# A change to a kernel

A Trainium2 kernel in Tile for eight cores. Each change is traced through the code before it is run; then its result is given, and at the end why.

## The inputs

From the reference program:

~~~python
kernel_name = 'mk_recurrent_d2_jaxref_r8_2f5461'
~~~

The reference program's inputs, by name, type and shape, before any split over the cores:

~~~text
L0_attn_hidden_states: bfloat16 [1, 2048, 128]
L0_attn_norm_weight: bfloat16 [128]
L0_attn_Lambda_re: bfloat16 [32]
L0_attn_Lambda_im: bfloat16 [32]
L0_attn_log_step: bfloat16 [32]
L0_attn_B_re: bfloat16 [32, 128]
L0_attn_B_im: bfloat16 [32, 128]
L0_attn_C_re: bfloat16 [128, 32]
L0_attn_C_im: bfloat16 [128, 32]
L0_attn_D: bfloat16 [128]
L0_ffn_w_gate: bfloat16 [352, 128]
L0_ffn_w_up: bfloat16 [352, 128]
L0_ffn_w_down: bfloat16 [128, 352]
L1_attn_w_attn: bfloat16 [128, 384]
L1_attn_b_attn: bfloat16 [384]
L1_attn_w_proj: bfloat16 [128, 128]
L1_attn_b_proj: bfloat16 [128]
L1_ffn_Wg: bfloat16 [128, 8]
L1_ffn_bg: bfloat16 [8]
L1_ffn_W1: bfloat16 [8, 128, 512]
L1_ffn_b1: bfloat16 [8, 512]
L1_ffn_W2: bfloat16 [8, 512, 128]
L1_ffn_b2: bfloat16 [8, 128]
~~~

## The kernel

This version passes the check below.

~~~python
import math
import ml_dtypes
import numpy as np
import concourse.bass as bass
from concourse import mybir
F32 = mybir.dt.float32
BF = mybir.dt.bfloat16
I32 = mybir.dt.int32
U16 = mybir.dt.uint16
A = mybir.AluOpType
AF = mybir.ActivationFunctionType
AX = mybir.AxisListType
G8 = [list(range(8))]
MAGIC = 12582912.0
NEG = -1.0e30
def input_shard_spec():
    ax = ("core_a", "core_b", "hbm")
    return {
        "L0_attn_hidden_states": (None, ax, None),
        "L0_ffn_w_gate": (ax, None),
        "L0_ffn_w_up": (ax, None),
        "L0_ffn_w_down": (ax, None),
    }
def _consts():
    ident = np.eye(128, dtype=np.float32)
    off = np.zeros((128, 1), np.float32)
    off[:64] = 0.25
    m1 = np.zeros((128, 128), np.float32)
    m2 = np.zeros((128, 128), np.float32)
    rep = np.zeros((128, 128), np.float32)
    s1re = np.zeros((128, 128), np.float32)
    s1im = np.zeros((128, 128), np.float32)
    s2re = np.zeros((128, 128), np.float32)
    s2im = np.zeros((128, 128), np.float32)
    for m in range(128):
        mm = m % 64
        m1[mm, m] = 1.0
        p = m % 32
        rep[p, m] = 1.0
        if mm < 32:
            m2[mm + 32, m] = -1.0
            s1re[p, m] = 1.0
            s2im[p, m] = 1.0
        else:
            m2[mm - 32, m] = 1.0
            s1im[p, m] = 1.0
            s2re[p, m] = -1.0
    loneg = np.zeros((128, 1), np.float32)
    for r in range(128):
        a, rr = r // 32 % 2, r % 32
        if a == 0 and 8 <= rr < 16:
            loneg[r] = -1.0
        if a == 1 and 16 <= rr < 24:
            loneg[r] = -1.0
    rank8 = np.tile((8 - np.arange(8, dtype=np.float32))[None], (128, 1))
    f = np.concatenate([ident, loneg, rank8], axis=1)
    sel = np.concatenate([m1, m2, s1re, s1im, s2re, s2im], axis=1)[0:64]
    iota = np.arange(256, dtype=np.float32)[None]
    identb = np.eye(128, dtype=np.float32)
    tok = np.arange(256) % 128 // 32
    brhs = np.zeros((9, 256), np.float32)
    brhs[0] = 1.0
    bcon = np.zeros((9, 8, 128), np.float32)
    for r in range(4):
        brhs[1 + r] = tok == r
        brhs[5 + r] = tok > r
        for hh in range(2):
            bcon[1 + r, :, hh * 64 + 25 + r] = 1.0
            bcon[5 + r, :, hh * 64 + 32 + 25 + r] = NEG
    for hh in range(2):
        bcon[0, :, hh * 64 + 32 + 24] = 1.0
    bc9 = np.concatenate([bcon.reshape(9, 1024), brhs], axis=1).astype(ml_dtypes.bfloat16)
    er = np.zeros((128, 4 * 128), np.float32)
    tri = np.zeros((128, 32), np.float32)
    trt = np.zeros((128, 32), np.float32)
    k = np.arange(32)
    for row in list(range(32, 64)) + list(range(96, 128)):
        rr = row % 32
        for r in range(4):
            er[row, r * 128 + 32 * r + rr] = 1.0
        tri[row] = np.where(k > rr, NEG, 0.0)
        trt[row] = np.where(rr > k, NEG, 0.0)
    b = np.concatenate([identb, er, tri, trt], axis=1).astype(ml_dtypes.bfloat16)
    pid = np.zeros((8, 32), np.float32)
    for i in range(8):
        for j in range(8):
            pid[i, j] = 256.0 * max(i - 1 - j, 0)
            pid[i, 16 + j] = 1.0 if j < i else 0.0
            pid[i, 24 + j] = 256.0 * (i - j) if j < i else 0.0
        pid[i, 8] = 1.0
    return f, sel, iota, b, bc9, pid
def kernel(tc, ins, outs):
    nc = tc.nc
    V, S, P, PE, SY = nc.vector, nc.scalar, nc.gpsimd, nc.tensor, nc.sync
    f_np, sel_np, iota_np, b_np, bc9_np, pid_np = _consts()
    f_d = nc.inline_tensor(f_np, name="cst_f")
    sel_d = nc.inline_tensor(sel_np, name="cst_sel")
    iota_d = nc.inline_tensor(iota_np, name="cst_iota")
    b_d = nc.inline_tensor(b_np, name="cst_b")
    bc9_d = nc.inline_tensor(bc9_np, name="cst_b9")
    pid_d = nc.inline_tensor(pid_np, name="cst_pid")
    NF, NB = f_np.shape[1], b_np.shape[1]
    sb_cm = tc.sbuf_pool(name="sb", bufs=1)
    sb = sb_cm.__enter__()
    def T(shape, dt, name):
        return sb.tile(shape, dt, name=name, tag=name)
    def bc(ap, shape):
        return ap.to_broadcast(shape)
    col = lambda ap: ap[:].rearrange("(p o) -> p o", o=1)
    row = lambda ap: ap[:].rearrange("(o f) -> o f", o=1)
    pid = SY.partition_id()
    S.preload_act_table_set("natural_log_exp_and_others")
    xb = T([128, 2, 128], BF, "xb")
    SY.dma_start(out=xb[:], in_=ins["L0_attn_hidden_states"][0].rearrange("(t p) h -> p t h", p=128))
    wq_in = T([88, 192], BF, "wq_in")
    S.dma_start(out=wq_in[0:44, 0:128], in_=ins["L0_ffn_w_gate"][:, :])
    S.dma_start(out=wq_in[44:88, 0:128], in_=ins["L0_ffn_w_up"][:, :])
    S.dma_start(out=wq_in[:, 128:192], in_=ins["L0_ffn_w_down"][:, :].flatten().rearrange("(p f) -> p f", f=64))
    par = T([128, 3], BF, "par")
    for c, nm in enumerate(["L0_attn_log_step", "L0_attn_Lambda_re", "L0_attn_Lambda_im"]):
        src = ins[nm][:].rearrange("(o p f) -> o p f", o=1, f=1).to_broadcast([4, 32, 1])
        SY.dma_start(out=par[:, c:c + 1], in_=src)
    pidt = T([128, 32], F32, "pidt")
    SY.dma_start(out=pidt[:], in_=pid_d[bass.ds(pid, 1), :].to_broadcast([128, 32]))
    iota = T([128, 256], F32, "iota")
    SY.dma_start(out=iota[:], in_=iota_d[:, :].to_broadcast([128, 256]))
    cf = T([128, NF], F32, "cf")
    SY.dma_start(out=cf[:], in_=f_d[:, :])
    bri = T([32, 2, 128], BF, "bri")
    P.dma_start(out=bri[:, 0, :], in_=ins["L0_attn_B_re"][:, :])
    P.dma_start(out=bri[:, 1, :], in_=ins["L0_attn_B_im"][:, :])
    cri = T([128, 2, 32], BF, "cri")
    P.dma_start(out=cri[:, 0, :], in_=ins["L0_attn_C_re"][:, :])
    P.dma_start(out=cri[:, 1, :], in_=ins["L0_attn_C_im"][:, :])
    dn = T([128, 2], BF, "dn")
    P.dma_start(out=dn[:, 0:1], in_=col(ins["L0_attn_D"]))
    P.dma_start(out=dn[:, 1:2], in_=col(ins["L0_attn_norm_weight"]))
    sel = T([64, 6 * 128], F32, "sel")
    SY.dma_start(out=sel[:], in_=sel_d[:, :])
    m1, m2, s1re, s1im, s2re, s2im = (sel[:, i * 128:(i + 1) * 128] for i in range(6))
    wat = T([128, 384], BF, "wat")
    SY.dma_start(out=wat[:], in_=ins["L1_attn_w_attn"][:, :])
    NZ = 1024 + 256 + 128 + 8 + 128 + 128 + 512 + 256
    zrow = T([128, NZ], BF, "zrow")
    V.memset(zrow[:], 0.0)
    bsel = zrow[:, 0:1024].rearrange("p (s r) -> p s r", s=8)
    ones = zrow[:, 1024:1280]
    o_ = 1280
    bv = zrow[:, o_:o_ + 128]
    bg = zrow[:, o_ + 128:o_ + 136]
    bpj = zrow[:, o_ + 136:o_ + 264]
    b2p = zrow[:, o_ + 264:o_ + 392]
    b1p = zrow[:, o_ + 392:o_ + 904]
    ohT = zrow[:, o_ + 904:o_ + 1160]
    SY.dma_start(out=zrow[0:9, 0:1280], in_=bc9_d[:, :])
    bat = T([1, 384], BF, "bat")
    SY.dma_start(out=bat[:], in_=row(ins["L1_attn_b_attn"]))
    cb = T([128, NB], BF, "cb")
    SY.dma_start(out=cb[:], in_=b_d[:, :])
    SY.dma_start(out=bg[0:1, :], in_=row(ins["L1_ffn_bg"]))
    SY.dma_start(out=bpj[0:1, :], in_=row(ins["L1_attn_b_proj"]))
    b2r = T([8, 128], BF, "b2r")
    SY.dma_start(out=b2r[:], in_=ins["L1_ffn_b2"][:, :])
    SY.dma_start(out=b1p[0:8, :], in_=ins["L1_ffn_b1"][:, :])
    wgt = T([128, 8], BF, "wgt")
    SY.dma_start(out=wgt[:], in_=ins["L1_ffn_Wg"][:, :])
    wpj = T([128, 128], BF, "wpj")
    SY.dma_start(out=wpj[:], in_=ins["L1_attn_w_proj"][:, :])
    W1 = T([128, 8, 512], BF, "W1")
    W2 = T([128, 4, 8, 128], BF, "W2")
    ident, loneg, rank8 = cf[:, 0:128], cf[:, 128:129], cf[:, 129:137]
    identb = cb[:, 0:128]
    er = cb[:, 128:640].rearrange("p (r q) -> p r q", r=4)
    tri, trt = cb[:, 640:672], cb[:, 672:704]
    eps = T([128, 4], F32, "eps")
    V.memset(eps[:, 0:1], 1e-5)
    V.memset(eps[:, 1:2], 1e-11)
    QK1 = T([128, 2, 8, 256], BF, "QK1")
    QK2 = T([128, 2, 8, 256], BF, "QK2")
    for q_ in (QK1, QK2):
        P.memset(q_[:], 0.0)
    Vt = T([128, 16, 18], BF, "Vt")
    V.memset(Vt[:], 1.0)
    wsel = T([128, 8, 128], BF, "wsel")
    V.memset(wsel[:], 0.0)
    ps_cm = tc.psum_pool(name="ps0", bufs=1)
    ps = ps_cm.__enter__()
    def PT(shape, dt, tag, bufs):
        return ps.tile(shape, dt, name=tag, tag=tag, bufs=bufs)
    TP = lambda dt=F32: PT([128, 512], dt, "tp", 2)
    GU = lambda: PT([128, 512], F32, "gu", 4)
    def quant(src, npart, nblk, name, shrink, floor, out, last=V):
        n = nblk * 16
        am = T([npart, nblk], F32, name + "am")
        sc = T([npart, nblk], F32, name + "sc")
        rs = T([npart, nblk], F32, name + "rs")
        t = T([npart, n], F32, name + "t")
        p_ = T([npart, n], F32, name + "p")
        a_ = T([npart, n], F32, name + "a")
        b_ = T([npart, n], BF, name + "b")
        QM = 6291456.0
        s3 = src.rearrange("p (b k) -> p b k", k=16)
        V.tensor_reduce(am[:], s3, AX.X, A.max, apply_absolute_value=True)
        V.tensor_scalar(sc[:], am[:], 1.0 / 6.0, floor, A.mult, A.max)
        V.reciprocal(rs[:], sc[:])
        if shrink != 1.0:
            V.tensor_scalar(rs[:], rs[:], shrink, None, A.mult)
        rb = bc(rs[:].unsqueeze(2), [npart, nblk, 16])
        scb = bc(sc[:].unsqueeze(2), [npart, nblk, 16])
        t3 = t[:].rearrange("p (b k) -> p b k", k=16)
        V.tensor_tensor(t3, s3, rb, A.mult)
        V.tensor_scalar(p_[:].bitcast(I32), t[:].bitcast(I32), 0x7F800000, None, A.bitwise_and)
        V.tensor_scalar(p_[:], p_[:], 1.0, None, A.max)
        V.scalar_tensor_tensor(a_[:], p_[:], QM, t[:], A.mult, A.add)
        V.scalar_tensor_tensor(b_[:], p_[:], -QM, a_[:], A.mult, A.add)
        last.tensor_tensor(out.rearrange("p (b k) -> p b k", k=16), b_[:].rearrange("p (b k) -> p b k", k=16), scb, A.mult)
    st = T([128, 2, 6], F32, "st")
    mv = T([128, 2, 2], F32, "mv")
    for t in range(2):
        V.bn_stats(st[:, t, :], xb[:, t, :])
        V.bn_aggr(mv[:, t, :], st[:, t, :])
    le = T([128, 2, 2], F32, "le")
    S.activation(le[:, 0, :], mv[:, :, 1], AF.Ln, bias=eps[:, 0:1])
    S.activation(le[:, 1, :], mv[:, :, 1], AF.Ln, bias=eps[:, 1:2], scale=1.0 + 1e-6)
    S.activation(le[:], le[:], AF.Exp, scale=-0.5)
    xn = T([128, 2, 128], F32, "xn")
    un = T([128, 2, 128], F32, "un")
    for t in range(2):
        V.tensor_scalar(xn[:, t, :], xb[:, t, :], mv[:, t, 0:1], le[:, 0, t:t + 1], A.subtract, A.mult)
        V.tensor_scalar(un[:, t, :], xb[:, t, :], mv[:, t, 0:1], le[:, 1, t:t + 1], A.subtract, A.mult)
    sp = T([128, 8], F32, "sp")
    dt_, rho, th, lr, li = (sp[:, i:i + 1] for i in range(5))
    S.activation(dt_, par[:, 0:1], AF.Exp)
    V.tensor_copy(sp[:, 3:5], par[:, 1:3])
    V.tensor_tensor(rho, lr, dt_, A.mult)
    V.tensor_scalar(th, li, dt_, 1.0 / (2 * math.pi), A.mult, A.mult)
    wm = T([128, 9], F32, "wm")
    S.activation(wm[:], pidt[:, 0:9], AF.Exp, scale=rho)
    S.preload_act_table_set("silu_and_others")
    ph = T([128, 2, 264], F32, "ph")
    kk = T([128, 2, 264], F32, "kk")
    trig = T([128, 2, 264], F32, "trig")
    for c, off in enumerate((0.25, 0.0)):
        V.tensor_scalar(ph[:, c, 0:256], iota[:], th, off, A.mult, A.add)
        V.tensor_scalar(ph[:, c, 256:264], pidt[:, 24:32], th, off, A.mult, A.add)
    V.tensor_scalar(kk[:], ph[:], MAGIC, -MAGIC, A.add, A.add)
    V.tensor_tensor(ph[:], ph[:], kk[:], A.subtract)
    S.activation(trig[:], ph[:], AF.Sin, scale=2 * math.pi)
    COS, SIN = trig[:, 0, 0:256], trig[:, 1, 0:256]
    ZTt = T([128, 256], F32, "ZTt")
    P.tensor_copy(ZTt[0:64], trig[0:64, 0, 0:256])
    P.tensor_copy(ZTt[64:128], trig[64:128, 1, 0:256])
    ZT = ZTt[:]
    rr = wm[:, 8:9]
    P.tensor_tensor(wm[:, 0:8], wm[:, 0:8], pidt[:, 16:24], A.mult)
    wre = T([128, 8], F32, "wre")
    wim = T([128, 8], F32, "wim")
    P.tensor_tensor(wre[:], wm[:, 0:8], trig[:, 0, 256:264], A.mult)
    P.tensor_tensor(wim[:], wm[:, 0:8], trig[:, 1, 256:264], A.mult)
    lb = T([32, 16], F32, "lb")
    lre, lim, n2, cre, cim, q0, q1, lri, lii = (lb[:, i:i + 1] for i in range(9))
    lr3, li3 = sp[0:32, 3:4], sp[0:32, 4:5]
    V.tensor_tensor(q0, lr3, lr3, A.mult)
    V.scalar_tensor_tensor(n2, li3, li3, q0, A.mult, A.add)
    V.reciprocal(n2, n2)
    V.tensor_scalar(lb[:, 7:9], sp[0:32, 3:5], n2, None, A.mult)
    V.tensor_scalar(lre, COS[0:32, 1:2], rr[0:32], -1.0, A.mult, A.add)
    V.tensor_scalar(lim, SIN[0:32, 1:2], rr[0:32], None, A.mult)
    V.tensor_tensor(q0, lre, lri, A.mult)
    V.tensor_tensor(q1, lre, lii, A.mult)
    V.scalar_tensor_tensor(cre, lim, lii, q0, A.mult, A.add)
    V.scalar_tensor_tensor(cim, lim, lri, q1, A.mult, A.subtract)
    bb = T([32, 2, 128], F32, "bb")
    b0 = T([32, 2, 128], F32, "b0")
    V.tensor_scalar(b0[:, 0, :], bri[:, 1, :], cim, None, A.mult)
    V.tensor_scalar(b0[:, 1, :], bri[:, 0, :], cim, None, A.mult)
    V.scalar_tensor_tensor(bb[:, 0, :], bri[:, 0, :], cre, b0[:, 0, :], A.mult, A.subtract)
    V.scalar_tensor_tensor(bb[:, 1, :], bri[:, 1, :], cre, b0[:, 1, :], A.mult, A.add)
    pb = TP()
    PE.matmul(pb[:, 0:128], bb[:, 0, :], s1re[0:32, :], start=True, stop=False)
    PE.matmul(pb[:, 0:128], bb[:, 1, :], s1im[0:32, :], start=False, stop=True)
    PE.matmul(pb[:, 128:256], bb[:, 0, :], s2re[0:32, :], start=True, stop=False)
    PE.matmul(pb[:, 128:256], bb[:, 1, :], s2im[0:32, :], start=False, stop=True)
    dnf = T([128, 3], F32, "dnf")
    P.tensor_copy(dnf[:, 0:2], dn[:])
    P.tensor_tensor(dnf[:, 2:3], dnf[:, 0:1], dnf[:, 1:2], A.mult)
    BT = T([128, 256], F32, "BT")
    S.mul(BT[:], pb[:, 0:256], dnf[:, 1:2])
    dgD = T([128, 128], F32, "dgD")
    P.tensor_scalar(dgD[:], ident, dnf[:, 2:3], 1.0, A.mult, A.mult)
    ct = T([128, 128], F32, "ct")
    P.tensor_scalar(ct[:, 0:32], cri[:, 0, :], 2.0, 0.0, A.mult, A.add)
    P.tensor_scalar(ct[:, 32:64], cri[:, 1, :], -2.0, 0.0, A.mult, A.add)
    P.tensor_scalar(ct[:, 64:96], cri[:, 1, :], -2.0, 0.0, A.mult, A.add)
    P.tensor_scalar(ct[:, 96:128], cri[:, 0, :], -2.0, 0.0, A.mult, A.add)
    pct = TP()
    PE.transpose(pct[:, 0:128], ct[:], ident)
    Cw = T([128, 128], F32, "Cw")
    S.copy(Cw[:], pct[:, 0:128])
    for a in range(2):
        for hh in range(2):
            dst = wsel[:, :, hh * 64 + a * 32:hh * 64 + a * 32 + 24].rearrange("p s (r d) -> p s r d", r=3)
            src = wat[:, a * 128:(a + 1) * 128].rearrange("p (s h d) -> p s h d", h=2, d=8)[:, :, hh, :]
            dstb = bsel[0:1, :, hh * 64 + a * 32:hh * 64 + a * 32 + 24].rearrange("p s (r d) -> p s r d", r=3)
            srcb = bat[:, a * 128:(a + 1) * 128].rearrange("p (s h d) -> p s h d", h=2, d=8)[:, :, hh, :]
            P.tensor_copy(dst, bc(src.unsqueeze(2), [128, 8, 3, 8]))
            P.tensor_copy(dstb, bc(srcb.unsqueeze(2), [1, 8, 3, 8]))
    P.tensor_copy(bv[0:1, :], bat[:, 256:384])
    P.tensor_scalar(b2p[0:8, :], b2r[:], 2.0, 0.0, A.mult, A.add)
    SY.dma_start(out=W1[:], in_=ins["L1_ffn_W1"].rearrange("e k f -> k e f"))
    for c in range(4):
        SY.dma_start(out=W2[:, c], in_=ins["L1_ffn_W2"][:, c * 128:(c + 1) * 128, :].rearrange("e k d -> k e d"))
    wdq = T([88, 192], F32, "wdq")
    quant(wq_in[:], 88, 12, "qw", 1.0 - 2.0 ** -14, 1e-12, wdq[:])
    pw = TP()
    PE.transpose(pw[:, 0:88], wdq[:, 0:128], ident[0:88, 0:88])
    wT = T([128, 88], F32, "wT")
    S.copy(wT[:], pw[:, 0:88])
    wgu = T([128, 8, 88], F32, "wgu")
    wd_d = nc.dram_tensor("wd_gather", [8, 88 * 64], F32)
    with tc.collective(replica_groups=G8, shared_outs=[wgu[:], wd_d[:, :]], sems=1) as cc:
        n = cc.remote_dma_broadcast_einops(wgu[:], wT[:], remote_sem=cc.sems[0], repeat="R p f -> S p R f")
        n += cc.remote_dma_broadcast_einops(
            wd_d[:, :].rearrange("r (p f) -> r p f", f=64), wdq[:, 128:192], remote_sem=cc.sems[0], repeat="R p f -> S R p f")
        cc.wait_inc(cc.sems[0], n, acquire=[wgu[:], wd_d[:, :]])
    wdn = T([128, 352], F32, "wdn")
    SY.dma_start(out=wdn[:], in_=wd_d[:, :].flatten().rearrange("(h n) -> h n", n=352))
    xq = T([128, 256], F32, "xq")
    quant(xn[:].rearrange("p t h -> p (t h)"), 128, 16, "qx", 1.0, 1e-12, xq[:])
    xqT = T([128, 256], F32, "xqT")
    unT = T([128, 256], F32, "unT")
    pu = TP()
    for t in range(2):
        PE.transpose(pu[:, t * 128:(t + 1) * 128], un[:, t, :], ident)
    S.copy(unT[:], pu[:, 0:256])
    px = TP()
    for t in range(2):
        PE.transpose(px[:, t * 128:(t + 1) * 128], xq[:, t * 128:(t + 1) * 128], ident)
    S.copy(xqT[:], px[:, 0:256])
    p12 = PT([128, 512], F32, "p12", 1)
    PE.matmul(p12[:, 0:256], BT[:, 0:128], unT[:], start=True, stop=True)
    PE.matmul(p12[:, 256:512], BT[:, 128:256], unT[:], start=True, stop=True)
    v1 = T([128, 256], F32, "v1")
    v2 = T([128, 256], F32, "v2")
    V.tensor_tensor(v1[:], p12[:, 0:256], COS, A.mult)
    V.tensor_tensor(v2[:], p12[:, 256:512], SIN, A.mult)
    V.tensor_tensor(v1[:], v1[:], v2[:], A.add)
    z = T([128, 256], F32, "z")
    rb256 = bc(rr, [128, 256])
    V.tensor_tensor_scan(z[:], rb256, v1[:], 0.0, A.mult, A.add)
    zl = T([64, 1], F32, "zl")
    V.tensor_copy(zl[:], z[0:64, 255:256])
    zg = T([64, 8], F32, "zg")
    with tc.collective(replica_groups=G8, shared_outs=[zg[:]], sems=1) as cc:
        n = cc.remote_dma_broadcast_einops(zg[:], zl[:], remote_sem=cc.sems[0], repeat="R p f -> S p (R f)")
        cc.wait_inc(cc.sems[0], n, acquire=[zg[:]])
    pq = T([64, 2], F32, "pq")
    junk = T([64, 16], F32, "junk")
    V.scalar_tensor_tensor(junk[:, 0:8], zg[:], 1.0, wre[0:64, :], A.mult, A.mult, accum_out=pq[:, 0:1])
    V.scalar_tensor_tensor(junk[:, 8:16], zg[:], 1.0, wim[0:64, :], A.mult, A.mult, accum_out=pq[:, 1:2])
    pzi = TP()
    PE.matmul(pzi[:, 0:1], m1[0:64, :], pq[:, 0:1], start=True, stop=False)
    PE.matmul(pzi[:, 0:1], m2[0:64, :], pq[:, 1:2], start=False, stop=True)
    zi = T([128, 1], F32, "zi")
    V.tensor_copy(zi[:], pzi[:, 0:1])
    V.tensor_tensor_scan(z[:], rb256, v1[:], zi[:], A.mult, A.add)
    zr = T([128, 256], F32, "zr")
    V.tensor_tensor(zr[:], z[:], ZT, A.mult)
    pss = PT([128, 2, 128], F32, "pss", 1)
    for t in range(2):
        PE.matmul(pss[:, t, :], unT[:, t * 128:(t + 1) * 128], dgD[:], start=True, stop=False)
        PE.matmul(pss[:, t, :], zr[:, t * 128:(t + 1) * 128], Cw[:], start=False, stop=True)
    wdT = T([128, 3, 128], F32, "wdT")
    for c in range(3):
        w = 128 if c < 2 else 96
        pd = TP()
        PE.transpose(pd[0:w, 0:128], wdn[:, c * 128:c * 128 + w], ident)
        S.copy(wdT[0:w, c, :], pd[0:w, 0:128])
    hq = T([128, 2, 352], F32, "hq")
    hqT = T([128, 3, 256], F32, "hqT")
    pdn = []
    for t in range(2):
        pg, pup = GU(), GU()
        PE.matmul(pg[:, 0:352].rearrange("p (r c) -> p r c", r=8), xqT[:, t * 128:(t + 1) * 128], wgu[:, :, 0:44], start=True, stop=True)
        PE.matmul(pup[:, 0:352].rearrange("p (r c) -> p r c", r=8), xqT[:, t * 128:(t + 1) * 128], wgu[:, :, 44:88], start=True, stop=True)
        sg = T([128, 352], F32, f"sg{t}")
        hh = T([128, 352], F32, f"hh{t}")
        S.activation(sg[:], pg[:, 0:352], AF.Silu)
        V.tensor_tensor(hh[:], sg[:], pup[:, 0:352], A.mult)
        quant(hh[:], 128, 22, f"qh{t}", 1.0, 1e-12, hq[:, t, :], last=P if t == 0 else V)
    for t in range(2):
        for c in range(3):
            w = 128 if c < 2 else 96
            ph_ = TP()
            PE.transpose(ph_[0:w, 0:128], hq[:, t, c * 128:c * 128 + w], ident)
            S.copy(hqT[0:w, c, t * 128:(t + 1) * 128], ph_[0:w, 0:128])
    gd = T([128, 2, 128], F32, "gd")
    x2 = T([128, 2, 128], F32, "x2")
    s0 = T([128, 2, 128], F32, "s0")
    for t in range(2):
        pdw = GU()
        for c in range(3):
            w = 128 if c < 2 else 96
            PE.matmul(pdw[:, 0:128], hqT[0:w, c, t * 128:(t + 1) * 128], wdT[0:w, c, :], start=(c == 0), stop=(c == 2))
        S.activation(gd[:, t, :], pdw[:, 0:128], AF.Silu)
        V.tensor_tensor(s0[:, t, :], pss[:, t, :], xn[:, t, :], A.add)
        V.tensor_tensor(s0[:, t, :], s0[:, t, :], gd[:, t, :], A.mult)
        V.tensor_tensor(x2[:, t, :], s0[:, t, :], xb[:, t, :], A.add)
    tc.keep_in_program_order(S.preload_act_table_set("natural_log_exp_and_others"))
    for t in range(2):
        V.bn_stats(st[:, t, :], x2[:, t, :])
        V.bn_aggr(mv[:, t, :], st[:, t, :])
    le2 = T([128, 2], F32, "le2")
    S.activation(le2[:], mv[:, :, 1], AF.Ln, bias=eps[:, 0:1])
    S.activation(le2[:], le2[:], AF.Exp, scale=-0.5)
    y2 = T([128, 2, 128], F32, "y2")
    for t in range(2):
        V.tensor_scalar(y2[:, t, :], x2[:, t, :], mv[:, t, 0:1], le2[:, t:t + 1], A.subtract, A.mult)
    y2b = T([128, 2, 128], BF, "y2b")
    P.tensor_copy(y2b[:], y2[:])
    py = TP()
    for t in range(2):
        PE.transpose(py[:, t * 128:(t + 1) * 128], y2[:, t, :], ident)
    xh = T([128, 256], BF, "xh")
    xl = T([128, 256], BF, "xl")
    S.copy(xh[:], py[:, 0:256])
    V.tensor_tensor(xl[:], py[:, 0:256], xh[:], A.subtract)
    qkh = T([128, 8, 256], BF, "qkh")
    qks = T([128, 8, 256], BF, "qks")
    for s2 in range(4):
        pk = GU()
        for s in range(2):
            o = pk[:, s * 256:(s + 1) * 256]
            PE.matmul(o, bsel[:, 2 * s2 + s, :], ones, start=True, stop=False)
            PE.matmul(o, wsel[:, 2 * s2 + s, :], xh[:], start=False, stop=False)
            PE.matmul(o, wsel[:, 2 * s2 + s, :], xl[:], start=False, stop=True)
        hi = qkh[:, 2 * s2:2 * s2 + 2, :].rearrange("p s f -> p (s f)")
        S.copy(hi, pk[:])
        V.scalar_tensor_tensor(qks[:, 2 * s2:2 * s2 + 2, :].rearrange("p s f -> p (s f)"), hi, loneg, pk[:], A.mult, A.add)
    vs = T([128, 2, 128], BF, "vs")
    pv_ = TP()
    for t in range(2):
        PE.matmul(pv_[:, t * 128:(t + 1) * 128], xh[:, t * 128:(t + 1) * 128], wat[:, 256:384], start=True, stop=False)
        PE.matmul(pv_[:, t * 128:(t + 1) * 128], ones[:, 0:128], bv, start=False, stop=True)
    S.copy(vs[:].rearrange("p t d -> p (t d)"), pv_[:, 0:256])
    with tc.collective(replica_groups=G8, shared_outs=[QK1[:], QK2[:], Vt[:]], sems=5) as cc:
        pat = dict(rearrange="R (a p) S f -> S p a R f", sizes=dict(a=2))
        for k_, (q_, h) in enumerate([(QK1, 0), (QK1, 1), (QK2, 0), (QK2, 1)]):
            d = q_[64 * h + 32:64 * h + 64]
            n = cc.remote_dma_broadcast_einops(d, qks[64 * h:64 * h + 64], remote_sem=cc.sems[k_], **pat)
            cc.wait_inc(cc.sems[k_], n, acquire=[d])
        n = cc.remote_dma_broadcast_einops(
            Vt[:, :, 1:17].rearrange("p (r t) d -> p r t d", t=2), vs[:], remote_sem=cc.sems[4],
            rearrange="R p t (S d) -> S p R t d")
        cc.wait_inc(cc.sems[4], n, acquire=[Vt[:]])
    plg = TP()
    for t in range(2):
        o = plg[:, t * 8:(t + 1) * 8]
        PE.matmul(o, xh[:, t * 128:(t + 1) * 128], wgt[:], start=True, stop=False)
        PE.matmul(o, xl[:, t * 128:(t + 1) * 128], wgt[:], start=False, stop=False)
        PE.matmul(o, ones[:, 0:128], bg, start=False, stop=True)
    lg = T([128, 2, 8], F32, "lg")
    V.tensor_copy(lg[:], plg[:, 0:16].rearrange("p (t e) -> p t e", t=2))
    mx = T([128, 2], F32, "mx")
    V.tensor_reduce(mx[:], lg[:], AX.X, A.max)
    mxb = bc(mx[:].unsqueeze(2), [128, 2, 8])
    eq = T([128, 2, 8], F32, "eq")
    V.tensor_tensor(eq[:], lg[:], mxb, A.is_equal)
    V.tensor_tensor(eq[:], eq[:], bc(rank8.unsqueeze(1), [128, 2, 8]), A.mult)
    mc = T([128, 2], F32, "mc")
    V.tensor_reduce(mc[:], eq[:], AX.X, A.max)
    oh = T([128, 2, 8], F32, "oh")
    V.tensor_tensor(oh[:], eq[:], bc(mc[:].unsqueeze(2), [128, 2, 8]), A.is_equal)
    ex = T([128, 2, 8], F32, "ex")
    V.tensor_tensor(ex[:], lg[:], mxb, A.subtract)
    S.activation(ex[:], ex[:], AF.Exp)
    tw = T([128, 2], F32, "tw")
    V.tensor_reduce(tw[:], ex[:], AX.X, A.add)
    V.reciprocal(tw[:], tw[:])
    ohb = T([128, 2, 8], BF, "ohb")
    V.tensor_copy(ohb[:], oh[:])
    pot = TP(BF)
    for t in range(2):
        PE.transpose(pot[0:8, t * 128:(t + 1) * 128], ohb[:, t, :], identb)
    S.copy(ohT[0:8, :], pot[0:8, 0:256])
    dg = T([128, 2, 8, 128], BF, "dg")
    for t in range(2):
        for e in range(8):
            V.tensor_scalar(dg[:, t, e, :], identb, oh[:, t, e:e + 1], None, A.mult)
    tc.keep_in_program_order(S.preload_act_table_set("exp_and_others"))
    ps_cm.__exit__(None, None, None)
    ps_cm = tc.psum_pool(name="ps1", bufs=1, reuse_waits="tile")
    ps = ps_cm.__enter__()
    STt = lambda dt=F32: ps.tile([128, 512], dt, name="st", tag="st", bufs=3)
    pP_cm = tc.sbuf_pool(name="pp", bufs=20)
    pP = pP_cm.__enter__()
    pvt = ps.tile([128, 2, 16, 16], F32, name="pv", tag="pv", bufs=1)
    mneg = T([128, 16, 2], BF, "mneg")
    mpart = T([128, 16, 2, 2], F32, "mpart")
    RS8 = 8.0 ** -0.5
    Q1 = QK1[:].rearrange("p a r f -> p a (r f)")
    Q2 = QK2[:].rearrange("p a r f -> p a (r f)")
    osrc = T([128, 16, 16], BF, "osrc")
    rden = T([128, 2, 16], F32, "rden")
    zpv = T([128, 512], BF, "zpv")
    V.memset(zpv[:], 0.0)
    PE.matmul(pvt[:].rearrange("p a b c -> p (a b c)"), zpv[:, 0:128], zpv[:], start=True, stop=True)
    def s_unit(i, ch, h):
        n = (i + 1) * 128
        w = min(1024, n - ch)
        r0 = 64 * h
        q = slice(i * 128, (i + 1) * 128)
        sp_ = ps.tile([128, 1024], F32, name="sp", tag="sp", bufs=2)
        for b in range(0, w, 512):
            wb = min(512, w - b)
            last = ch + b + wb == n
            wf = wb - 128 if last else wb
            if last:
                d = sp_[:, b + wf:b + wb]
                PE.matmul(d, Q1[r0:r0 + 61, 0, q], Q1[r0:r0 + 61, 1, q], start=True, stop=True)
                for r in range(4):
                    PE.matmul(d[:, 32 * r:32 * r + 32], er[r0:r0 + 64, r, :], tri[r0:r0 + 64, :],
                              start=False, stop=True, skip_group_check=True)
            if wf:
                PE.matmul(sp_[:, b:b + wf], Q1[r0:r0 + 57, 0, q], Q1[r0:r0 + 57, 1, ch + b:ch + b + wf], start=True, stop=True)
        if n <= 1024:
            V.tensor_reduce(mneg[:, i, h:h + 1], sp_[:, 0:w], AX.X, A.max, negate=True)
        else:
            V.tensor_reduce(mpart[:, i, h, ch // 1024:ch // 1024 + 1], sp_[:, 0:w], AX.X, A.max)
            if ch + w == n:
                V.tensor_reduce(mneg[:, i, h:h + 1], mpart[:, i, h, :], AX.X, A.max, negate=True)
        if ch + w == n:
            SY.dma_start(out=Q2[r0 + 56:r0 + 57, 0, q], in_=mneg[:, i, h:h + 1])
    def st_unit(i, c, h):
        nb = i + 1
        r0 = 64 * h
        kb = min(4, nb - c)
        q = slice(i * 128, (i + 1) * 128)
        st_ = STt()
        for b in range(kb):
            j = c + b
            K = 61 if j == i else 57
            d = st_[:, b * 128:(b + 1) * 128]
            PE.matmul(d, Q2[r0:r0 + K, 1, j * 128:(j + 1) * 128], Q2[r0:r0 + K, 0, q], start=True, stop=True)
            if j == i:
                for r in range(4):
                    PE.matmul(d[:, 32 * r:32 * r + 32], er[r0:r0 + 64, r, :], trt[r0:r0 + 64, :],
                              start=False, stop=True, skip_group_check=True)
        pt = pP.tile([128, 512], BF, name="pt", tag="pt")
        S.activation(pt[:, 0:kb * 128], st_[:, 0:kb * 128], AF.Exp, scale=RS8)
        return (i, h, c, kb, pt)
    def pv_unit(i, h, c, kb, pt):
        for b in range(kb):
            j = c + b
            PE.matmul(pvt[:, h, i, :], pt[:, b * 128:(b + 1) * 128], Vt[:, j, 2 * h:2 * h + 16],
                      start=False, stop=True, skip_group_check=True)
    def norm(i0, i1):
        for h in range(2):
            dcol, o0 = (0, 1) if h == 0 else (15, 7)
            V.reciprocal(rden[:, h, i0:i1], pvt[:, h, i0:i1, dcol])
            V.tensor_tensor(osrc[:, i0:i1, 8 * h:8 * h + 8], pvt[:, h, i0:i1, o0:o0 + 8],
                            bc(rden[:, h, i0:i1].unsqueeze(2), [128, i1 - i0, 8]), A.mult)
    XM = T([128, 8, 256], BF, "XM")
    hT = T([128, 4, 256], BF, "hT")
    tht = T([128, 4, 256], F32, "tht")
    ob = T([128, 2, 8, 128], BF, "ob")
    z2 = T([128, 2, 128], F32, "z2")
    g2 = T([128, 2, 128], F32, "g2")
    def moe_x(e2):
        pm = STt()
        for e in range(2):
            for t in range(2):
                PE.matmul(pm[:, e * 256 + t * 128:e * 256 + (t + 1) * 128], y2b[:, t, :], dg[:, t, 2 * e2 + e, :], start=True, stop=True)
        S.copy(XM[:, 2 * e2:2 * e2 + 2, :].rearrange("p e f -> p (e f)"), pm[:])
        yield 512, 480, 0, True
    def moe_h(cc_):
        pm = STt()
        o = pm[:, 0:256]
        for e in range(8):
            PE.matmul(o, W1[:, e, cc_ * 128:(cc_ + 1) * 128], XM[:, e, :], start=(e == 0), stop=False)
            if e in (2, 5):
                yield 768, 0, 0, False
        PE.matmul(o, b1p[:, cc_ * 128:(cc_ + 1) * 128], ohT[:], start=False, stop=True)
        S.activation(tht[:, cc_, :], o, AF.Tanh, scale=0.5)
        V.scalar_tensor_tensor(hT[:, cc_, :], tht[:, cc_, :], 1.0, o, A.add, A.mult)
        yield 768, 260, 330, True
    def moe_o(t, eh):
        pm = STt()
        for c in range(4):
            PE.matmul(pm[:].rearrange("p (e d) -> p e d", e=4), hT[:, c, t * 128:(t + 1) * 128],
                      W2[:, c, 4 * eh:4 * eh + 4, :], start=(c == 0), stop=(c == 3))
            if c == 1:
                yield 1024, 0, 0, False
        S.copy(ob[:, t, 4 * eh:4 * eh + 4, :].rearrange("p e d -> p (e d)"), pm[:])
        yield 1024, 480, 0, True
    def moe_y():
        pm = STt()
        for t in range(2):
            o = pm[:, t * 128:(t + 1) * 128]
            for e in range(8):
                PE.matmul(o, dg[:, t, e, :], ob[:, t, e, :], start=(e == 0), stop=False)
                if e == 4:
                    yield 640, 0, 0, False
            PE.matmul(o, ohT[:, t * 128:(t + 1) * 128], b2p, start=False, stop=True)
            V.tensor_scalar(z2[:, t, :], o, tw[:, t:t + 1], 0.5, A.mult, A.mult)
            if t == 0:
                yield 640, 0, 0, False
        S.activation(g2[:], z2[:], AF.Tanh, scale=0.5)
        V.scalar_tensor_tensor(g2[:], g2[:], 1.0, z2[:], A.add, A.mult)
        yield 640, 300, 600, True
    def moe():
        for e in range(4):
            yield from moe_x(e)
        for c in range(4):
            yield from moe_h(c)
        for t in range(2):
            for e in range(2):
                yield from moe_o(t, e)
        yield from moe_y()
    seq = [1, 4, 7, 15, 14, 13, 12, 11, 10, 9, 8, 6, 5, 3, 2, 0]
    s_list = [(i, ch, h) for i in seq for ch in range(0, (i + 1) * 128, 1024) for h in range(2)]
    st_list = [(i, c, h) for i in seq for c in range(0, i + 1, 4) for h in range(2)]
    COLN, LINK, DMAL, SW, T0 = 0.6, 110.0, 2300.0, 110.0, 3000.0
    with tc.manual_schedule(engines={PE.engine}):
        lane = [0.0, 0.0]
        dve = act = 0.0
        mode, open_moe, gen = 64, False, moe()
        sp_free, st_free = [T0, T0 + 300], [0.0, 0.0, 0.0]
        ready, pvq, xready, xnext = {}, [], 0.0, 0.0
        while s_list or st_list or pvq or gen:
            cand = []
            if s_list:
                i, ch, h = s_list[0]
                cand.append((max(lane[h] + (SW if mode == 128 else 0), sp_free[0]), 0, "s"))
            if st_list and st_list[0][0::2] in ready:
                i, c, h = st_list[0]
                cand.append((max(lane[h] + (SW if mode == 128 else 0), st_free[0], ready[(i, h)]), 1, "t"))
            if pvq:
                full = len(pvq) >= 4 or not st_list
                base = max(lane) + (SW if mode == 64 else 0)
                t0 = max(base, pvq[min(3, len(pvq) - 1)][0])
                cand.append((t0 + (0 if full else 3000), 2, "p"))
            if gen:
                base = max(lane) + (SW if mode == 64 else 0)
                t0 = max(base, xready, 0.0 if open_moe else st_free[0])
                cand.append((max(t0, xnext), 3, "x"))
            t0, _, kind = min(cand)
            if kind == "s":
                i, ch, h = s_list.pop(0)
                n = (i + 1) * 128
                w = min(1024, n - ch)
                last = ch + w == n
                lane[h] = t0 + w * COLN + (110 if last else 0)
                lane[1 - h] = max(lane[1 - h], t0 + 25)
                dve = max(dve, lane[h] + LINK) + w / 0.96 + 66 + (70 if last and n > 1024 else 0)
                sp_free = [sp_free[1], dve + LINK]
                if last:
                    ready[(i, h)] = dve + DMAL
                s_unit(i, ch, h)
                mode = 64
            elif kind == "t":
                i, c, h = st_list.pop(0)
                kb = min(4, i + 1 - c)
                lane[h] = t0 + kb * 128 * COLN + (110 if c + kb == i + 1 else 0)
                lane[1 - h] = max(lane[1 - h], t0 + 25)
                act = max(act, lane[h] + LINK) + kb * 106.7 + 50
                st_free = st_free[1:] + [act + LINK]
                pvq.append((act + LINK, st_unit(i, c, h)))
                mode = 64
            elif kind == "p":
                todo, pvq = pvq[:4], pvq[4:]
                t0 = max(max(lane) + (SW if mode == 64 else 0), todo[-1][0])
                lane = [t0 + 27 * sum(u[3] for _, u in todo)] * 2
                for _, u in todo:
                    pv_unit(*u)
                mode = 128
            else:
                step = next(gen, None)
                if step is None:
                    gen = None
                    continue
                cols, ta, tv, done = step
                base = max(lane) + (SW if mode == 64 else 0)
                t0 = max(base, xready, 0.0 if open_moe else st_free[0])
                lane = [t0 + cols * COLN] * 2
                xnext = t0 + (0 if t0 < T0 else 1500)
                open_moe = not done
                if done:
                    fin_ = lane[0] + LINK
                    if ta:
                        act = max(act, fin_) + ta
                        fin_ = act + LINK
                    if tv:
                        dve = max(dve, fin_) + tv
                        fin_ = dve + LINK
                    xready = fin_
                    st_free = st_free[1:] + [fin_]
                mode = 128
    norm(7, 16)
    norm(0, 7)
    O = T([128, 2, 128], BF, "O")
    with tc.collective(replica_groups=G8, shared_outs=[O[:]], sems=1) as cc:
        n = cc.remote_dma_broadcast_einops(O[:], osrc[:], remote_sem=cc.sems[0], rearrange="R p (S t) d -> S p t (R d)", sizes=dict(t=2))
        cc.wait_inc(cc.sems[0], n, acquire=[O[:]])
    pot2 = STt(BF)
    for t in range(2):
        PE.transpose(pot2[:, t * 128:(t + 1) * 128], O[:, t, :], identb)
    OT = T([128, 256], BF, "OT")
    V.tensor_copy(OT[:], pot2[:, 0:256])
    pf = STt()
    outt = T([128, 2, 128], BF, "outt")
    fin = T([128, 2, 128], F32, "fin")
    for t in range(2):
        o = pf[:, t * 128:(t + 1) * 128]
        PE.matmul(o, OT[:, t * 128:(t + 1) * 128], wpj[:], start=True, stop=False)
        PE.matmul(o, ones[:, 0:128], bpj, start=False, stop=True)
    V.scalar_tensor_tensor(fin[:].rearrange("p t d -> p (t d)"), pf[:, 0:256], 0.5, g2[:].rearrange("p t d -> p (t d)"), A.mult, A.mult)
    V.tensor_tensor(outt[:], fin[:], x2[:], A.add)
    every = T([128, 8, 256], BF, "every")
    with tc.collective(replica_groups=G8, shared_outs=[every[:]], sems=1) as cc:
        n = cc.remote_dma_broadcast_einops(every[:], outt[:].rearrange("p t d -> p (t d)"), remote_sem=cc.sems[0], repeat="R p f -> S p R f")
        cc.wait_inc(cc.sems[0], n, acquire=[every[:]])
    SY.dma_start(out=outs[0][0].rearrange("(r p) h -> p r h", p=128), in_=every[:].rearrange("p r (t h) -> p (r t) h", h=128))
    pP_cm.__exit__(None, None, None)
    ps_cm.__exit__(None, None, None)
    sb_cm.__exit__(None, None, None)
~~~

## The check

Each version is built for the chip and then run in the instruction-level simulator with its race detector on. The run must end, and the outputs must be finite and agree with the reference within bounds. A version can fail by a data race, a semaphore race, a deadlock, NaN or inf, wrong values, a read of memory that it has not written, or a refusal by the build. The simulator fills memory that was never written with NaN and refuses most reads of bytes that still belong to an earlier tile. Tile gives a tile its slot at its first write; tiles of one tag take their slots in the order in which the code first writes them, while other ready work may be reordered; a deadlock over slots is found when the kernel is built.

## Change 1, to the kernel above

~~~diff
--- before.py
+++ after.py
@@ -515,14 +515,16 @@
             wb = min(512, w - b)
             last = ch + b + wb == n
             wf = wb - 128 if last else wb
+            if wf:
+                PE.matmul(sp_[:, b:b + wf], Q1[r0:r0 + 57, 0, q], Q1[r0:r0 + 57, 1, ch + b:ch + b + wf], start=True, stop=True)
             if last:
                 d = sp_[:, b + wf:b + wb]
                 PE.matmul(d, Q1[r0:r0 + 61, 0, q], Q1[r0:r0 + 61, 1, q], start=True, stop=True)
                 for r in range(4):
                     PE.matmul(d[:, 32 * r:32 * r + 32], er[r0:r0 + 64, r, :], tri[r0:r0 + 64, :],
                               start=False, stop=True, skip_group_check=True)
-            if wf:
-                PE.matmul(sp_[:, b:b + wf], Q1[r0:r0 + 57, 0, q], Q1[r0:r0 + 57, 1, ch + b:ch + b + wf], start=True, stop=True)
+            if b + wb < w:
+                yield
         if n <= 1024:
             V.tensor_reduce(mneg[:, i, h:h + 1], sp_[:, 0:w], AX.X, A.max, negate=True)
         else:
@@ -531,6 +533,7 @@
                 V.tensor_reduce(mneg[:, i, h:h + 1], mpart[:, i, h, :], AX.X, A.max, negate=True)
         if ch + w == n:
             SY.dma_start(out=Q2[r0 + 56:r0 + 57, 0, q], in_=mneg[:, i, h:h + 1])
+        yield
     def st_unit(i, c, h):
         nb = i + 1
         r0 = 64 * h
@@ -572,27 +575,27 @@
             for t in range(2):
                 PE.matmul(pm[:, e * 256 + t * 128:e * 256 + (t + 1) * 128], y2b[:, t, :], dg[:, t, 2 * e2 + e, :], start=True, stop=True)
         S.copy(XM[:, 2 * e2:2 * e2 + 2, :].rearrange("p e f -> p (e f)"), pm[:])
-        yield 512, 480, 0, True
+        yield
     def moe_h(cc_):
         pm = STt()
         o = pm[:, 0:256]
         for e in range(8):
             PE.matmul(o, W1[:, e, cc_ * 128:(cc_ + 1) * 128], XM[:, e, :], start=(e == 0), stop=False)
             if e in (2, 5):
-                yield 768, 0, 0, False
+                yield
         PE.matmul(o, b1p[:, cc_ * 128:(cc_ + 1) * 128], ohT[:], start=False, stop=True)
         S.activation(tht[:, cc_, :], o, AF.Tanh, scale=0.5)
         V.scalar_tensor_tensor(hT[:, cc_, :], tht[:, cc_, :], 1.0, o, A.add, A.mult)
-        yield 768, 260, 330, True
+        yield
     def moe_o(t, eh):
         pm = STt()
         for c in range(4):
             PE.matmul(pm[:].rearrange("p (e d) -> p e d", e=4), hT[:, c, t * 128:(t + 1) * 128],
                       W2[:, c, 4 * eh:4 * eh + 4, :], start=(c == 0), stop=(c == 3))
             if c == 1:
-                yield 1024, 0, 0, False
+                yield
         S.copy(ob[:, t, 4 * eh:4 * eh + 4, :].rearrange("p e d -> p (e d)"), pm[:])
-        yield 1024, 480, 0, True
+        yield
     def moe_y():
         pm = STt()
         for t in range(2):
@@ -600,102 +603,72 @@
             for e in range(8):
                 PE.matmul(o, dg[:, t, e, :], ob[:, t, e, :], start=(e == 0), stop=False)
                 if e == 4:
-                    yield 640, 0, 0, False
+                    yield
             PE.matmul(o, ohT[:, t * 128:(t + 1) * 128], b2p, start=False, stop=True)
             V.tensor_scalar(z2[:, t, :], o, tw[:, t:t + 1], 0.5, A.mult, A.mult)
             if t == 0:
-                yield 640, 0, 0, False
+                yield
         S.activation(g2[:], z2[:], AF.Tanh, scale=0.5)
         V.scalar_tensor_tensor(g2[:], g2[:], 1.0, z2[:], A.add, A.mult)
-        yield 640, 300, 600, True
+        yield
     def moe():
         for e in range(4):
             yield from moe_x(e)
         for c in range(4):
             yield from moe_h(c)
+        yield
+        yield
         for t in range(2):
             for e in range(2):
                 yield from moe_o(t, e)
+        yield
         yield from moe_y()
     seq = [1, 4, 7, 15, 14, 13, 12, 11, 10, 9, 8, 6, 5, 3, 2, 0]
     s_list = [(i, ch, h) for i in seq for ch in range(0, (i + 1) * 128, 1024) for h in range(2)]
-    st_list = [(i, c, h) for i in seq for c in range(0, i + 1, 4) for h in range(2)]
-    COLN, LINK, DMAL, SW, T0 = 0.6, 110.0, 2300.0, 110.0, 3000.0
+    st_q = [[(i, c, h) for i in seq for c in range(0, i + 1, 4)] for h in range(2)]
+    LAGS, LAGP = 3, 2
+    gen = moe()
+    done_at, pvq = {}, []
+    cred = [0, 0]
+    def emit_st(k, h, lim):
+        if lim <= 0:
+            return 0
+        for hh in (1 - h, h):
+            if st_q[hh]:
+                i, c, _ = st_q[hh][0]
+                if (i, hh) in done_at and done_at[(i, hh)] + LAGS <= k:
+                    st_q[hh].pop(0)
+                    pvq.append((k, st_unit(i, c, hh)))
+                    return 128 * min(4, i + 1 - c)
+        return 0
     with tc.manual_schedule(engines={PE.engine}):
-        lane = [0.0, 0.0]
-        dve = act = 0.0
-        mode, open_moe, gen = 64, False, moe()
-        sp_free, st_free = [T0, T0 + 300], [0.0, 0.0, 0.0]
-        ready, pvq, xready, xnext = {}, [], 0.0, 0.0
-        while s_list or st_list or pvq or gen:
-            cand = []
+        for _ in range(6):
+            next(gen)
+        k = 0
+        budget = 0
+        while s_list or st_q[0] or st_q[1] or pvq:
+            h = k % 2
             if s_list:
-                i, ch, h = s_list[0]
-                cand.append((max(lane[h] + (SW if mode == 128 else 0), sp_free[0]), 0, "s"))
-            if st_list and st_list[0][0::2] in ready:
-                i, c, h = st_list[0]
-                cand.append((max(lane[h] + (SW if mode == 128 else 0), st_free[0], ready[(i, h)]), 1, "t"))
-            if pvq:
-                full = len(pvq) >= 4 or not st_list
-                base = max(lane) + (SW if mode == 64 else 0)
-                t0 = max(base, pvq[min(3, len(pvq) - 1)][0])
-                cand.append((t0 + (0 if full else 3000), 2, "p"))
-            if gen:
-                base = max(lane) + (SW if mode == 64 else 0)
-                t0 = max(base, xready, 0.0 if open_moe else st_free[0])
-                cand.append((max(t0, xnext), 3, "x"))
-            t0, _, kind = min(cand)
-            if kind == "s":
                 i, ch, h = s_list.pop(0)
-                n = (i + 1) * 128
-                w = min(1024, n - ch)
-                last = ch + w == n
-                lane[h] = t0 + w * COLN + (110 if last else 0)
-                lane[1 - h] = max(lane[1 - h], t0 + 25)
-                dve = max(dve, lane[h] + LINK) + w / 0.96 + 66 + (70 if last and n > 1024 else 0)
-                sp_free = [sp_free[1], dve + LINK]
-                if last:
-                    ready[(i, h)] = dve + DMAL
-                s_unit(i, ch, h)
-                mode = 64
-            elif kind == "t":
-                i, c, h = st_list.pop(0)
-                kb = min(4, i + 1 - c)
-                lane[h] = t0 + kb * 128 * COLN + (110 if c + kb == i + 1 else 0)
-                lane[1 - h] = max(lane[1 - h], t0 + 25)
-                act = max(act, lane[h] + LINK) + kb * 106.7 + 50
-                st_free = st_free[1:] + [act + LINK]
-                pvq.append((act + LINK, st_unit(i, c, h)))
-                mode = 64
-            elif kind == "p":
-                todo, pvq = pvq[:4], pvq[4:]
-                t0 = max(max(lane) + (SW if mode == 64 else 0), todo[-1][0])
-                lane = [t0 + 27 * sum(u[3] for _, u in todo)] * 2
-                for _, u in todo:
-                    pv_unit(*u)
-                mode = 128
+                w = min(1024, (i + 1) * 128 - ch)
+                if ch + w == (i + 1) * 128:
+                    done_at[(i, h)] = k
+                parts = s_unit(i, ch, h)
+                budget = min(budget, 512) + w
+                for _ in parts:
+                    budget -= emit_st(k, h, budget)
             else:
-                step = next(gen, None)
-                if step is None:
-                    gen = None
-                    continue
-                cols, ta, tv, done = step
-                base = max(lane) + (SW if mode == 64 else 0)
-                t0 = max(base, xready, 0.0 if open_moe else st_free[0])
-                lane = [t0 + cols * COLN] * 2
-                xnext = t0 + (0 if t0 < T0 else 1500)
-                open_moe = not done
-                if done:
-                    fin_ = lane[0] + LINK
-                    if ta:
-                        act = max(act, fin_) + ta
-                        fin_ = act + LINK
-                    if tv:
-                        dve = max(dve, fin_) + tv
-                        fin_ = dve + LINK
-                    xready = fin_
-                    st_free = st_free[1:] + [fin_]
-                mode = 128
+                budget = 1024
+            for _ in range(3):
+                budget -= emit_st(k, h, budget)
+            if k % 2 == 1 or not s_list:
+                while pvq and pvq[0][0] + LAGP <= k + (0 if s_list else 1):
+                    pv_unit(*pvq.pop(0)[1])
+            if k >= 6 and s_list:
+                next(gen, None)
+            k += 1
+        for _ in gen:
+            pass
     norm(7, 16)
     norm(0, 7)
     O = T([128, 2, 128], BF, "O")
~~~

### Trace

1. The hunks in order.
 - `s_unit`, first hunk: the `wf` matmul moves ahead of the diagonal matmul and its four `er`/`tri` matmuls, and a `yield` appears between 512-column pieces. It touches `sp_` (tag "sp", 2 slots of two banks).
 - `s_unit`, second hunk: a closing `yield` after the DMA into `Q2`.
 - `moe_x`, `moe_h`, `moe_o`, `moe_y`: yields lose their tuples (tag "st", 3 slots).
 - `moe`: bare yields are added between stages.
 - Scheduler: the cost model goes. A counter `k`, two queues `st_q`, `emit_st`, `done_at`, `budget` and `pvq` replace it. It touches the order of PE instructions and the tags "st", "sp", "pt" (20 slots).

2. Accumulation bits in `sp_`. Does the new order lose a sum?
 - Take i=15, ch=1024, b=512: wb=512, `last` true, wf=384. The `wf` matmul (`start=True`) overwrites columns 512..895. The diagonal `d` (`start=True`) then clears the bits of the bank and writes columns 896..1023. Four matmuls with `start=False` add onto `d`.
 - The Trainium skill's PSUM page says that a first matmul clears bits, not data, over the bank and the quadrants written. The `wf` columns keep their data and nothing accumulates on them later.
 - The bits of `d` are set by `d` itself, and no `start=True` falls between it and the four additions. The masks land correctly.

3. Coverage of `sp_` before `V.tensor_reduce(... sp_[:, 0:w] ...)`.
 - i=0: w=128, wf=0, only `d`.
 - i=4: w=640; b=0 writes 512 columns through `wf`, then b=512 has wb=128, wf=0 and `d`.
 - i=15, ch=0: both pieces have `last` false and wf=512.
 - Every column is written. The yield test `b + wb < w` fires only before another piece, and `for _ in parts` always exhausts the generator, so each reduce and DMA is emitted.

4. Is an `st_unit` ever traced before the DMA that fills row 56 of its `Q2` columns?
 - `done_at[(i, h)] = k` is stored before the lazy body runs. The test is `done_at[(i, hh)] + LAGS <= k` with LAGS=3.
 - For (1,0), done at k=0, the first possible emission is k=3, by which time its `parts` loop has ended. At k=3, `hh` order is (0,1) and (1,0,0) is emitted. At k=4 comes (1,0,1), whose unit was done at k=1.
 - For n>1024 only the last chunk sets `done_at`. The write therefore precedes the read in trace order, and Tile creates the wait.

5. Slots of "st" with a MoE tile held open. Six `next(gen)` calls finish four `moe_x` and leave `moe_h(0)` stopped after e=5, with `pm` open. Its next step is at k=6.
 - Between come k=3: one unit; k=4: one; k=5: (4,0) with c=0 and 4; k=6: (4,1) with c=0 and 4. That is six `st_` tiles against three slots.
 - Would the third of them need `pm`'s slot? With strict rotation it would, and PE, held in code order, would block before the matmuls that finish `pm`.
 - Slots are taken from the free pool at the first write, however. `pm` holds one slot, and each `st_` is released by its `Exp` activation, so the six pass through the other two slots.
 - Only one generator exists, so at most one `pm` is open. Live tiles in code order are at most two of three. This closes on free-pool allocation.

6. Slots of "pt". A `pt` lives until its `pv_unit`, which PE meets later. If more than 20 were live, ACT would wait for a slot, "st" could fill, and PE might then never reach the `pv_unit`.
 - With `s_list` non-empty, an odd k flushes entries of tick k-2 or earlier. Entries of k-1 and k remain. The next flush comes after k+1 and k+2 have emitted, so four ticks are live at most.
 - Per tick the calls are at most two from `parts` (w above 512) plus three, so five. Four times five is 20, which just fits.
 - The budget tightens this: `min(budget, 512) + w` is at most 1536, and a full unit costs 512, so a tick emits at most three full units; partial units allow about four.
 - In the tail there are three calls per tick, and entries up to k-1 are flushed every tick, so fewer are live. No slot cycle arises here.

7. Slots of "sp". Units alternate h=0, h=1, each tile is finished and reduced within its own `parts`, and no second `sp_` opens meanwhile. One is live in code order, of two.
 - `mpart` for i≥8 is written at ch=0 and ch=1024; the order of `s_list` keeps ch=0 first for each h.
 - Since every pool has room at each point of code order, code order itself is a valid execution, with PE pinned to it.

8. PSUM hazards. The banks are 3 for "st", 4 for "sp" and 1 for "pv", 8 in all.
 - Units with r0=0 and r0=64 use different row tiles, and the skill's PSUM page warns that two TensorE writes from different row tiles must not meet in one bank at once.
 - Matmuls of an `st_unit` now interleave with an open `s_unit` of the other h, but the tiles are separate and two live tiles never share a bank. All matmuls of one `sp_` or `st_` use one r0 (K of 57, 61 or 64, each inside one 64-row tile).
 - A slot passes to the other h only after the reduce or activation has read it, and that reader waited for the earlier matmuls.
 - Full-row MoE matmuls stay in their own `pm`.

9. `pvt`. The zero matmul on `zpv` comes before the scheduled block and sets the bits of its bank. Each `pv_unit` uses `start=False`, and no other `start=True` enters that bank. Reordering of units changes only the addition order. Each `pv_unit` follows its `st_unit`, because `pvq` receives the unit's return value.

10. Completeness of the loops.
 - `s_list` holds (8 + 16)·2 = 48 units, so k=0..47.
 - `st_q` has 40 per head. Once `s_list` is empty, `budget = 1024` each tick and three calls are made; every `done_at` condition is met by k=50, so both queues empty and `pvq` drains.
 - MoE yields: 4 + 12 + 2 + 8 + 1 + 4 = 31. Six are taken first, and the loop offers steps at k=6..46, which is 41. `next(gen, None)` tolerates the end, and `for _ in gen: pass` finds nothing left.
 - `g2` and `z2` are thus written before the final use, and `norm` follows every `pv_unit`.

11. Names. `COLN`, `LINK`, `T0`, `lane` and the tuples have no remaining reader. `cred` is unused. `emit_st` reads `st_q`, `done_at` and `pvq`, all defined before its call. The loop's `h`, `w`, `i` shadow nothing needed later; `n` is reassigned before its next use. `hh` in `emit_st` is local.

12. Could the open `moe_h` sum be spoiled between steps? Its bits sit in its own bank, and the intervening `start=True` matmuls write other tiles' banks. In `moe_y` the `start=True` of t=1 clears bits after t=0 is complete, and its data stay.

13. Forecast: no fault was found. The riskiest new access is the run of `st_` tiles while `pm` is open, closed by free-pool slots given at first write; next is the "pt" count, closed by the bound of 20. The version is expected to pass.

Verdict before the run: it passes the check (chance of passing: 90 in 100).

### Result

The version passed the check.

## Why change 1 passed

A near version deadlocked:

~~~text
concourse.bass_interp.DeadlockException: Deadlock detected!
Tile pt_1048 (needed by I-1049, InstActivation from kernel.py::550) is waiting for a slot of tag 'pt' (without tag= or offset=, a tile's tag is its name) of pool 'pp' (bufs=20); all of that tag's slots are held by pt_1007, pt_1017, pt_1024, pt_1041, pt_798, pt_809, pt_838, pt_856, pt_863, pt_870, pt_888, pt_895, pt_910, pt_921, pt_932, pt_950, pt_957, pt_975, pt_982, pt_989.
Tile st_1067 (needed by I-1068, InstMatmult from kernel.py::544) is waiting for a slot of tag 'st' (without tag= or offset=, a tile's tag is its name) of pool 'ps1' (bufs=3); all of that tag's slots are held by st_1043, st_1050, st_825.
[cut]
~~~

From that version to this one (the hunks that bear on the fault; 7 others are left out):

~~~diff
--- before.py
+++ after.py
@@ -614,87 +617,57 @@
         for c in range(4):
             yield from moe_h(c)
+        yield
+        yield
         for t in range(2):
             for e in range(2):
                 yield from moe_o(t, e)
+        yield
         yield from moe_y()
     seq = [1, 4, 7, 15, 14, 13, 12, 11, 10, 9, 8, 6, 5, 3, 2, 0]
     s_list = [(i, ch, h) for i in seq for ch in range(0, (i + 1) * 128, 1024) for h in range(2)]
-    st_list = [(i, c, h) for i in seq for c in range(0, i + 1, 4) for h in range(2)]
-    COLN, LINK, DMAL, SW, T0 = 0.84, 110.0, 2300.0, 110.0, 3000.0
+    st_q = [[(i, c, h) for i in seq for c in range(0, i + 1, 4)] for h in range(2)]
+    LAGS, LAGP = 3, 2
+    gen = moe()
+    done_at, pvq = {}, []
+    cred = [0, 0]
+    def emit_st(k, h, lim):
+        if lim <= 0:
+            return 0
+        for hh in (1 - h, h):
+            if st_q[hh]:
+                i, c, _ = st_q[hh][0]
+                if (i, hh) in done_at and done_at[(i, hh)] + LAGS <= k:
+                    st_q[hh].pop(0)
+                    pvq.append((k, st_unit(i, c, hh)))
+                    return 128 * min(4, i + 1 - c)
+        return 0
     with tc.manual_schedule(engines={PE.engine}):
-        lane = [0.0, 0.0]
-        dve = act = 0.0
-        mode, open_moe, gen = 64, False, moe()
-        sp_free, st_free = [T0, T0 + 300], [0.0, 0.0, 0.0]
-        ready, pvq, xready, xnext = {}, [], 0.0, 0.0
-        while s_list or st_list or pvq or gen:
-            cand = []
+        for _ in range(6):
+            next(gen)
+        k = 0
+        budget = 0
+        while s_list or st_q[0] or st_q[1] or pvq:
+            h = k % 2
             if s_list:
-                i, ch, h = s_list[0]
-                cand.append((max(lane[h] + (SW if mode == 128 else 0), sp_free[0]), 0, "s"))
-            if st_list and st_list[0][0::2] in ready:
-                i, c, h = st_list[0]
-                cand.append((max(lane[h] + (SW if mode == 128 else 0), st_free[0], ready[(i, h)]), 1, "t"))
-            if pvq:
-                full = len(pvq) >= 4 or not st_list
-                base = max(lane) + (SW if mode == 64 else 0)
-                t0 = max(base, pvq[min(3, len(pvq) - 1)][0])
-                cand.append((t0 + (0 if full else 3000), 2, "p"))
-            if gen:
-                base = max(lane) + (SW if mode == 64 else 0)
-                t0 = max(base, xready, 0.0 if open_moe else st_free[0])
-                cand.append((max(t0, xnext), 3, "x"))
-            t0, _, kind = min(cand)
-            if kind == "s":
                 i, ch, h = s_list.pop(0)
-                n = (i + 1) * 128
-                w = min(1024, n - ch)
-                last = ch + w == n
-                lane[h] = t0 + w * COLN + (110 if last else 0)
-                lane[1 - h] = max(lane[1 - h], t0 + 25)
-                dve = max(dve, lane[h] + LINK) + w / 0.96 + 66 + (70 if last and n > 1024 else 0)
-                sp_free = [sp_free[1], dve + LINK]
-                if last:
-                    ready[(i, h)] = dve + DMAL
-                s_unit(i, ch, h)
-                mode = 64
-            elif kind == "t":
-                i, c, h = st_list.pop(0)
-                kb = min(4, i + 1 - c)
-                lane[h] = t0 + kb * 128 * COLN + (110 if c + kb == i + 1 else 0)
-                lane[1 - h] = max(lane[1 - h], t0 + 25)
-                act = max(act, lane[h] + LINK) + kb * 106.7 + 50
-                st_free = st_free[1:] + [act + LINK]
-                pvq.append((act + LINK, st_unit(i, c, h)))
-                mode = 64
-            elif kind == "p":
-                todo, pvq = pvq[:4], pvq[4:]
-                t0 = max(max(lane) + (SW if mode == 64 else 0), todo[-1][0])
-                lane = [t0 + 27 * sum(u[3] for _, u in todo)] * 2
-                for _, u in todo:
-                    pv_unit(*u)
-                mode = 128
+                w = min(1024, (i + 1) * 128 - ch)
+                if ch + w == (i + 1) * 128:
+                    done_at[(i, h)] = k
+                parts = s_unit(i, ch, h)
+                budget = min(budget, 512) + w
+                for _ in parts:
+                    budget -= emit_st(k, h, budget)
             else:
-                step = next(gen, None)
-                if step is None:
-                    gen = None
-                    continue
-                cols, ta, tv, done = step
-                base = max(lane) + (SW if mode == 64 else 0)
-                t0 = max(base, xready, 0.0 if open_moe else st_free[0])
-                lane = [t0 + cols * COLN] * 2
-                xnext = t0 + (0 if t0 < T0 else 1500)
-                open_moe = not done
-                if done:
-                    fin_ = lane[0] + LINK
-                    if ta:
-                        act = max(act, fin_) + ta
-                        fin_ = act + LINK
-                    if tv:
-                        dve = max(dve, fin_) + tv
-                        fin_ = dve + LINK
-                    xready = fin_
-                    st_free = st_free[1:] + [fin_]
-                mode = 128
+                budget = 1024
+            for _ in range(3):
+                budget -= emit_st(k, h, budget)
+            if k % 2 == 1 or not s_list:
+                while pvq and pvq[0][0] + LAGP <= k + (0 if s_list else 1):
+                    pv_unit(*pvq.pop(0)[1])
+            if k >= 6 and s_list:
+                next(gen, None)
+            k += 1
+        for _ in gen:
+            pass
     norm(7, 16)
     norm(0, 7)
~~~

The place most likely to break was the tag `pt`. Each `st_unit` takes one of 20 slots, and only a later `pv_unit` on PE, which `tc.manual_schedule` keeps in code order, gives it back.

The near version chose by `min(cand)` over modelled times, and no line limited the length of `pvq`. In its message all 20 `pt` slots are held, and pt_1048 (an activation) waits for one. The matmul into st_1067 waits for an `st` slot, held by st_1043, st_1050 and st_825. Likely the `pv_unit` calls that would free the `pt` tiles stand behind that matmul on PE, and st_825 is an open MoE `pm`.

Here `while pvq and pvq[0][0] + LAGP <= k + (0 if s_list else 1)` runs at every odd `k` and leaves only entries of ticks k-1 and k. At most four ticks are live, and each makes at most two calls from `parts` plus `range(3)`. Four times five is 20, and `budget` usually keeps it lower.

The kernel before the change has the same unbounded `pvq`. In the printed lines it differs from the near version only by `COLN` 0.6 against 0.84, so, as far as those lines show, only its modelled times protected it. The rule of slots comes from the message, the bound from the code.

The trace in hindsight. The forecast was right, and step 6 decided it: it named the cycle of `pt`, ACT, `st` and PE that the near message shows, and bounded the live tiles by 20. The counts hold on recount: 48 `s_unit` calls, 40 units per head, 31 MoE yields, and six `st_` tiles while `pm` is open.

Step 5 rested on slots coming from a free pool instead of strict rotation. The near message agrees: st_825 is still held while the much later st_1043 and st_1050 occupy the other two slots. The pass settles for the build that neither tag forms a cycle; the row-tile reasoning of step 8 is not settled for a chip by it.

To carry over. When a hand-written order for one engine is replaced, count the tiles of each tag that are open at every point of that order, and find the line that bounds the queue of deferred consumers against `bufs`. A cost model without such a line gives no bound.
